# A change to a kernel

A Trainium2 kernel in Tile for eight cores. Each change is traced through the code before it is run; then its result is given, and at the end why.

## The inputs

From the reference program:

~~~python
kernel_name = 'mk_adj_resnorm_d2_adj_r2_654072'
~~~

The reference program's inputs, by name, type and shape, before any split over the cores:

~~~text
x: bfloat16 [64, 128, 64]
adj: bfloat16 [64, 128, 128]
L0_gnn_W1: bfloat16 [150, 64]
L0_gnn_b1: bfloat16 [64]
L0_gnn_W2: bfloat16 [64, 64]
L0_gnn_b2: bfloat16 [64]
L1_gnn_weight: bfloat16 [4, 1, 64, 64]
L1_gnn_bias: bfloat16 [1, 1, 64]
~~~

## The kernel

This version passes the check below. Parts that the changes do not touch are left out, as marked.

~~~python
import numpy as np
import ml_dtypes
from concourse import bass, mybir
F32 = mybir.dt.float32
BF = mybir.dt.bfloat16
F16 = mybir.dt.float16
ACT = mybir.ActivationFunctionType
ALU = mybir.AluOpType
AX = mybir.AxisListType
LN2 = float(np.log(2.0))
G = 8
THR = (-1.0, 8.0, 12.0, 16.0, 24.0, 32.0, 1.0e9)
def input_shard_spec():
    c = ("core_a", "core_b", "hbm")
    return {"x": (c, None, None), "adj": (c, None, None)}
def _bf(a):
    return np.asarray(a, np.float32).astype(ml_dtypes.bfloat16)
def _consts():
    ident = np.eye(128, dtype=np.float32)
    i64 = np.zeros((128, 64), np.float32)
    i64[np.arange(128), np.arange(128) % 64] = 1
    tri = (np.arange(128)[:, None] < np.arange(128)[None, :]).astype(np.float32)
    ones = np.ones((128, 128), np.float32)
# ... lines 24 to 40 left out
    carg = carg.reshape(64, 2560)
    cb = _bf(np.concatenate([ident, i64, tri, ones, row0], 1))
    selg = np.zeros((128, 1024), np.float16)
    for g in range(8):
        selg[g, g * 128:(g + 1) * 128] = 1
    iota = np.tile(np.arange(512, dtype=np.float16), (128, 1))
    ch = np.concatenate([np.eye(128, dtype=np.float16), iota, selg], 1)
    cf = np.zeros((128, 184), np.float32)
    k = np.arange(150, dtype=np.float64)
    e0 = np.exp(-0.1 * k * k)
# ... lines 51 to 61 left out
class _Own:
    def __init__(self, pool, suffix):
        self.pool, self.suffix = pool, suffix
    def tile(self, shape, dtype, name):
        return self.pool.tile(shape, dtype, name=name + self.suffix)
def kernel(tc, ins, outs):
    nc = tc.nc
    V, S, P, T, D = nc.vector, nc.scalar, nc.gpsimd, nc.tensor, nc.sync
# ... lines 70 to 72 left out
    ch_d = nc.inline_tensor(chn, name="ch_tab")
    cf_d = nc.inline_tensor(cfn, name="cf_tab")
    with (
        tc.sbuf_pool(name="cst", bufs=1) as cst,
        tc.sbuf_pool(name="wk", bufs=1) as wk,
        tc.sbuf_pool(name="rot", bufs=3) as rot,
# ... lines 79 to 83 left out
    ):
        bank = (bk0, bk1, bk2, bk3)
        fl = lambda t: t.rearrange("p a f -> p (a f)")
        mm = lambda o, l, r, st: T.matmul(o, lhsT=l, rhs=r, start=st, stop=False, skip_group_check=True)
        A = wk.tile([128, G, 128], BF, name="A")
        ld = lambda e, a, b: e.dma_start(out=A[:, a:b, :], in_=ins["adj"][a:b].rearrange("g n m -> n g m"))
        CB = cst.tile([128, cbn.shape[1]], BF, name="CB")
        CA = cst.tile([128, 20, 128], BF, name="CA")
        CF = cst.tile([128, cfn.shape[1]], F32, name="CF")
        CH = cst.tile([128, chn.shape[1]], F16, name="CH")
# ... lines 94 to 96 left out
        D.dma_start(out=CB[:, 0:128], in_=cb_d[:, 0:128])
# ... lines 98 to 100 left out
        D.dma_start(out=CF[:, 32:88], in_=cf_d[:, 32:88])
        D.dma_start(out=CB[:, 192:448], in_=cb_d[:, 192:448])
        D.dma_start(out=CH[:, 128:640], in_=ch_d[:, 128:640])
        lca(D, 16, 20)
        D.dma_start(out=CF[:, 0:32], in_=cf_d[:, 0:32])
        D.dma_start(out=CF[:, 88:184], in_=cf_d[:, 88:184])
        DS = wk.tile([128, 7, 128], BF, name="DS")
        WZ = wk.tile([128, 384], BF, name="WZ")
# ... lines 109 to 112 left out
        warm = pbig.tile([128, 2, 512], F32, name="warm", tag="big")
        for i in range(10):
            T.matmul(warm[:, i % 2, 0:384], lhsT=WZ[:, 0:128], rhs=WZ[:], start=True, stop=True)
        FI = wk.tile([128, 7, 8], BF, name="FI")
        c8 = wk.tile([128, 8], BF, name="c8")
        V.memset(c8[:], 8.0)
        W1b = cst.tile([128, 2, 128], BF, name="W1b")
        P.memset(W1b[:], 0.0)
        ident = CB[:, 0:128]
        I64 = CB[:, 128:192]
        tri = CB[:, 192:320]
        ones = CB[:, 320:448]
        row0 = CB[:, 448:576]
        ident16 = CH[:, 0:128]
        iota16 = CH[:, 128:640]
        selg = lambda g: CH[0:8, 640 + 128 * g:768 + 128 * g]
        sq = [wk.tile([128, 16], F32, name=f"sq{c}") for c in range(7)]
        TS = [wk.tile([128, 128], BF, name=f"TS{c}") for c in range(7)]
        pTs = [None] * 7
        def clamp(out, src, E=V):
            E.tensor_scalar(out=out, in0=src, scalar1=-4.0, scalar2=19.0, op0=ALU.max, op1=ALU.min)
        def square(c, E=V):
            d = DS[:, c, 32:48]
            E.tensor_tensor(out=sq[c][:], in0=d, in1=d, op=ALU.mult)
            E.tensor_tensor(out=DS[:, c, 0:16], in0=d, in1=d, op=ALU.mult)
        def low(c, E=V):
            E.tensor_tensor(out=DS[:, c, 16:32], in0=sq[c][:], in1=DS[:, c, 0:16], op=ALU.subtract)
        def turn(c):
            pTs[c] = bank[(0, 1, 2, 3, 1, 2, 3)[c]].tile([128, 128], BF, name=f"pT{c}", tag="b")
            T.transpose(out=pTs[c][:], in_=DS[:, c, :], identity=ident)
        def store(c):
            V.tensor_copy(out=TS[c][:], in_=pTs[c][:])
        top8 = wk.tile([128, G, 8], BF, name="top8")
        A8 = wk.tile([128, G, 128], BF, name="A8")
# ... lines 147 to 150 left out
        NB = 7
        width = [512] * 6 + [384]
        EA = wk.tile([128, NB, 4, 512], BF, name="EA")
        EB = wk.tile([128, NB, 512], BF, name="EB")
        held = {}
        def arg(c, j):
            pa = held[c, j] = pbig.tile([128, 2, 512], F32, name="pa", tag="big")
            for i in range(width[c] // 128):
                for h in range(2):
                    T.matmul(pa[:, h, 128 * i:128 * i + 128], lhsT=CA[:, 4 * (2 * j + h) + i, :], rhs=TS[c][:],
                             start=True, stop=True, skip_group_check=True)
        def ex(c, j):
            n = width[c]
            S.activation(out=EA[:, c, 2 * j:2 * j + 2, 0:n], in_=held[c, j][:, :, 0:n], func=ACT.Exp)
        def arg_tail(cs):
            pb = held[cs] = pbig.tile([128, 2, 512], F32, name="pb", tag="big")
            for u, c in enumerate(cs):
                for i in range(width[c] // 128):
                    T.matmul(pb[:, u, 128 * i:128 * i + 128], lhsT=CA[:, 16 + i, :], rhs=TS[c][:],
                             start=True, stop=True, skip_group_check=True)
        def ex_tail(cs):
            n = max(width[c] for c in cs)
            S.activation(out=EB[:, cs[0]:cs[-1] + 1, 0:n], in_=held[cs][:, 0:len(cs), 0:n], func=ACT.Exp)
        D.dma_start(out=CH[:, 0:128], in_=ch_d[:, 0:128])
        D.dma_start(out=CH[0:8, 640:1664], in_=ch_d[0:8, 640:1664])
        D.dma_start(out=CB[:, 128:192], in_=cb_d[:, 128:192])
        D.dma_start(out=CB[:, 448:], in_=cb_d[:, 448:])
        W1a = cst.tile([128, 64], BF, name="W1a")
        D.dma_start(out=W1a[:], in_=ins["L0_gnn_W1"][0:128, :])
        W1c = cst.tile([22, 64], BF, name="W1c")
        D.dma_start(out=W1c[:], in_=ins["L0_gnn_W1"][128:150, :])
        for q in range(4):
            D.dma_start(out=W1b[32 * q:32 * q + 22, q // 2, 64 * (q % 2):64 * (q % 2) + 64], in_=ins["L0_gnn_W1"][128:150, :])
        b1 = cst.tile([128, 1], BF, name="b1")
        b2 = cst.tile([128, 1], BF, name="b2")
        W2 = cst.tile([128, 64], BF, name="W2")
        WL = cst.tile([128, 4, 64], BF, name="WL")
# ... lines 188 to 191 left out
        b2r = cst.tile([1, 64], BF, name="b2r")
        D.dma_start(out=b2r[:], in_=ins["L0_gnn_b2"][:].rearrange("(o f) -> o f", o=1))
        X = wk.tile([128, G, 64], BF, name="X")
        D.dma_start(out=X[:], in_=ins["x"][:, :, :].rearrange("g n c -> n g c"))
        for h in (0, 64):
            D.dma_start(out=WL[h:h + 64, :, :], in_=ins["L1_gnn_weight"][:, 0, :, :].rearrange("k c o -> c k o"))
        bL = cst.tile([1, 64], BF, name="bL")
        D.dma_start(out=bL[:], in_=ins["L1_gnn_bias"][0, :, :])
        def hidden(c):
            n = width[c]
            pH = held["h", c] = pbig.tile([128, 2, 512], F32, name="pH", tag="big")
            for j in range(2):
                for h in range(2):
                    T.matmul(pH[64 * h:64 * h + 64, j, 0:n], lhsT=W1a[:], rhs=EA[:, c, 2 * j + h, 0:n], start=True, stop=False)
            for j in range(2):
                T.matmul(pH[:, j, 0:n], lhsT=W1b[64 * j:64 * j + 64, j, :], rhs=EB[64 * j:64 * j + 64, c, 0:n], start=False, stop=True)
        def hidden_act(c):
            n = width[c]
            h1 = held["h1", c] = wk.tile([128, 2, 512], BF, name=f"h1_{c}")
            S.activation(out=h1[:, :, 0:n], in_=held["h", c][:, :, 0:n], func=ACT.Softplus, bias=b1f[:])
        def feat(c):
            n = width[c]
            pG = held["g", c] = pbig.tile([128, 2, 512], F32, name="pG", tag="big")
            for j in range(2):
                for h in range(2):
                    T.matmul(pG[64 * j:64 * j + 64, h, 0:n], lhsT=W2[64 * h:64 * h + 64, :], rhs=held["h1", c][64 * h:64 * h + 64, j, 0:n],
                             start=True, stop=True)
        def feat_act(c):
            n = width[c]
            w2 = held["w", c] = wk.tile([128, 2, 512], BF, name=f"w2_{c}")
            S.activation(out=w2[:, :, 0:n], in_=held["g", c][:, :, 0:n], func=ACT.Softplus, bias=b2f[:])
        with tc.manual_schedule(engines={mybir.EngineType.Activation, mybir.EngineType.PE, mybir.EngineType.DVE, mybir.EngineType.Pool}):
            junk = rot.tile([128, 128], BF, name="junk")
            junkv = wk.tile([128, 16, 128], BF, name="junkv")
            deg = wk.tile([128, G], F32, name="deg")
            for g in range(4):
                S.activation(out=junk[:], in_=A[:, g, :], func=ACT.Sign, accum_out=deg[:, g:g + 1])
            cnt = lambda g: V.tensor_scalar(out=junkv[:, g, :], in0=A[:, g, :], scalar1=0.0, scalar2=None, op0=ALU.is_gt, op1=ALU.add,
                                            accum_out=deg[:, g:g + 1])
            sdeg = wk.tile([128, G], F32, name="sdeg")
# ... lines 232 to 251 left out
            dF = wk.tile([128, 6, 8], BF, name="dF")
# ... lines 253 to 257 left out
            pP = bk0.tile([128, 6, 8], F32, name="pP", tag="b")
# ... lines 259 to 265 left out
            dP = wk.tile([128, 6, 8], F32, name="dP")
            V.tensor_tensor(out=dP[:], in0=pP[:], in1=dF[:], op=ALU.mult)
            tot(0), tot(1)
            pos = wk.tile([128, 8], F32, name="pos")
# ... lines 270 to 274 left out
            PG = wk.tile([128, G, 512], BF, name="PG")
            pA = bk0.tile([128, 4, 128], F32, name="pA", tag="b")
            def onehot(g):
                (P if g in (6, 7) else V).tensor_scalar(out=PG[:, g, :], in0=iota16, scalar1=pos[:, g:g + 1], scalar2=None, op0=ALU.is_equal)
            def gather(g):
                for b in range(4):
                    mm(pA[:, b, :], PG[:, g, 128 * b:128 * b + 128], A8[:, g, :], g == 0 and b == 0)
# ... lines 282 to 284 left out
            gather(0)
            onehot(2), mr(3), onehot(3), store(3)
            arg_tail((0, 1))
            ex_tail((0, 1))
            gather(1), gather(2)
            mr(4), onehot(4), mr(5), onehot(5)
            arg(2, 0)
            ex(2, 0)
            gather(3), gather(4)
            mr(6), mr(7)
            pos16 = wk.tile([128, 8], F16, name="pos16")
            V.tensor_copy(out=pos16[:], in_=pos[:])
            arg(2, 1)
            ex(2, 1)
            gather(5), gather(6), gather(7)
            pp = bk2.tile([8, 128], F16, name="pp", tag="b")
# ... lines 301 to 303 left out
            over = wk.tile([128, 7, 8], BF, name="over")
            under = wk.tile([128, G, 128], BF, name="under")
            V.memset(over[:, 6, :], 0.0)
            V.tensor_scalar(out=under[:], in0=A[:], scalar1=0.0, scalar2=None, op0=ALU.is_lt, op1=ALU.add, accum_out=over[:, 6, 0:1])
            W1af = cst.tile([128, 64], F32, name="W1af")
            P.tensor_copy(out=W1af[:], in_=W1a[:])
            W1cf = cst.tile([22, 64], F32, name="W1cf")
            P.tensor_copy(out=W1cf[:], in_=W1c[:])
            W2f = cst.tile([64, 2, 64], F32, name="W2f")
            P.tensor_copy(out=W2f[:], in_=W2[0:64, :].unsqueeze(1).to_broadcast([64, 2, 64]))
            b1f = cst.tile([128, 1], F32, name="b1f")
            P.tensor_copy(out=b1f[:], in_=b1[:])
            onesf = cst.tile([64, 128], F32, name="onesf")
            P.memset(onesf[:], 1.0)
            b2p = cst.tile([1, 64], F32, name="b2p")
            P.tensor_copy(out=b2p[:], in_=b2r[:])
            WD = cst.tile([128, 4, 128], BF, name="WD")
            P.memset(WD[:], 0.0)
            bLr = cst.tile([128, 2, 64], BF, name="bLr")
            P.memset(bLr[:], 0.0)
            sd1 = wk.tile([128, G], F32, name="sd1")
            V.tensor_scalar(out=sd1[:], in0=sdeg[:], scalar1=1e-37, scalar2=None, op0=ALU.max)
            gt0 = wk.tile([128, G], F32, name="gt0")
            V.tensor_scalar(out=gt0[:], in0=sdeg[:], scalar1=0.0, scalar2=-1.0, op0=ALU.is_gt, op1=ALU.mult)
            dpw = wk.tile([128, G], F32, name="dpw")
            P.tensor_tensor(out=dpw[:], in0=sd1[:], in1=CF[:, 9:17], op=ALU.pow)
            ndinv = wk.tile([128, G], F32, name="ndinv")
            P.tensor_tensor(out=ndinv[:], in0=dpw[:], in1=gt0[:], op=ALU.mult)
            Sd = wk.tile([128, G, 64], F32, name="Sd")
            dinv = wk.tile([128, G], F32, name="dinv")
            Bn = wk.tile([128, G, 128], BF, name="Bn")
            for h in range(2):
                P.tensor_tensor(out=Bn[:, 4 * h:4 * h + 4, :], in0=A[:, 4 * h:4 * h + 4, :],
                                in1=ndinv[:, 4 * h:4 * h + 4].unsqueeze(2).to_broadcast([128, 4, 128]), op=ALU.mult)
            ez = wk.tile([128, G], F32, name="ez")
            V.tensor_scalar(out=ez[:], in0=sdeg[:], scalar1=0.0, scalar2=-1.0, op0=ALU.is_equal, op1=ALU.mult)
            V.tensor_scalar(out=ez[:], in0=ez[:], scalar1=1.0, scalar2=None, op0=ALU.add)
            dg = wk.tile([128, G, 128], BF, name="dg")
            P.tensor_tensor(out=dg[:], in0=ident.unsqueeze(1).to_broadcast([128, 8, 128]),
                            in1=ez[:].unsqueeze(2).to_broadcast([128, 8, 128]), op=ALU.mult)
            P.memset(Sd[:], 1.0 - 128.0 * LN2)
            arg(3, 0)
            ex(3, 0)
# ... lines 347 to 350 left out
            rk = wk.tile([128, 4, 8], BF, name="rk")
            for b in range(4):
                V.max(out=rk[:, b, :], in_=pA[:, b, :])
            deep = wk.tile([128, 6, 8], BF, name="deep")
            Aw = wk.tile([128, 128], BF, name="Aw")
# ... lines 356 to 371 left out
            posT = wk.tile([8, 128], F16, name="posT")
            V.tensor_copy(out=posT[:], in_=pp[:])
            keepwarm = bk0.tile([128, 384], F32, name="keepwarm", tag="b")
            def hot(n):
                for _ in range(n):
                    T.matmul(keepwarm[:], lhsT=WZ[:, 0:128], rhs=WZ[:], start=True, stop=True)
# ... lines 378 to 387 left out
            V.tensor_scalar(out=dinv[:], in0=ndinv[:], scalar1=-1.0, scalar2=None, op0=ALU.mult)
            LT = wk.tile([128, G, 128], BF, name="LT")
            Ln = wk.tile([128, G, 128], BF, name="Ln")
            L2 = wk.tile([128, G, 128], BF, name="L2")
            L3 = wk.tile([128, G, 128], BF, name="L3")
            half = lambda h: range(4 * h, 4 * h + 4)
            def flip(h, src, name):
                pB = held[name, h] = bank[h].tile([128, 4, 128], BF, name=f"{name}{h}", tag="b")
                for j, g in enumerate(half(h)):
                    T.transpose(out=pB[:, j, :], in_=src[:, g, :], identity=ident)
            def lap(h):
                for j, g in enumerate(half(h)):
                    V.scalar_tensor_tensor(out=LT[:, g, :], in0=held["pB", h][:, j, :], scalar=dinv[:, g:g + 1],
                                           in1=dg[:, g, :], op0=ALU.mult, op1=ALU.add)
            def power(h, src):
                p2 = held["p2", h] = bank[h].tile([128, 4, 128], F32, name=f"p2{h}", tag="b")
                for j, g in enumerate(half(h)):
                    T.matmul(p2[:, j, :], lhsT=Ln[:, g, :], rhs=src[:, g, :], start=True, stop=True, skip_group_check=True)
            def keep(h, dst, name):
                V.tensor_copy(out=dst[:, 4 * h:4 * h + 4, :], in_=held[name, h][:])
            nxt(2)
            V.tensor_scalar(out=over[:, 5, :], in0=deg[:], scalar1=64.0, scalar2=None, op0=ALU.is_gt)
            cw = wk.tile([128, 5, 8], F32, name="cw")
# ... lines 411 to 417 left out
            arg_tail((4, 5))
            hot(3)
# ... lines 420 to 422 left out
            z0 = wk.tile([64, 1], F32, name="z0")
            b2f = cst.tile([128, 1], F32, name="b2f")
            for a in range(2):
                clamp(dv[64 * a:64 * a + 64, :, 0], deep[0:64, 1, 4 * a:4 * a + 4])
            nxt(3), deal(0)
            drop(3), deal(1)
            nxt(4)
            drop(4), deal(2)
            nxt(5), deal(3)
            posb = wk.tile([128, 1024], F16, name="posb")
            def spread(h):
                pq = bk3.tile([128, 512], F32, name="pq", tag="b")
                for g in range(4):
                    T.matmul(pq[:, 128 * g:128 * g + 128], lhsT=selg(4 * h + g), rhs=posT[:], start=True, stop=True)
                V.tensor_copy(out=posb[:, 512 * h:512 * h + 512], in_=pq[:])
            TSd = wk.tile([128, 128], BF, name="TSd")
            DSd = wk.tile([128, 128], BF, name="DSd")
            EAd = wk.tile([128, 5, 512], BF, name="EAd")
            sqd = wk.tile([128, 16], F32, name="sqd")
            P.memset(DSd[:], 0.0)
            P.memset(DSd[:, 48:51], 1.0)
            def dense(i0):
                one = lambda name: bk2.tile([128, 512], F32, name=name, tag="b")
                for c in range(4):
                    clamp(DSd[:, 32:48].rearrange("p (j g k) -> p g j k", j=2, g=2),
                          A[:, 2 * c:2 * c + 2, bass.ds(i0, 8)].rearrange("p g (j k) -> p g j k", j=2))
                    d = DSd[:, 32:48]
                    V.tensor_tensor(out=sqd[:], in0=d, in1=d, op=ALU.mult)
                    V.tensor_tensor(out=DSd[:, 0:16], in0=d, in1=d, op=ALU.mult)
                    V.tensor_tensor(out=DSd[:, 16:32], in0=sqd[:], in1=DSd[:, 0:16], op=ALU.subtract)
                    pt = bk2.tile([128, 128], BF, name="ptd", tag="b")
                    T.transpose(out=pt[:], in_=DSd[:], identity=ident)
                    V.tensor_copy(out=TSd[:], in_=pt[:])
                    for q in range(5):
                        pa = one("pad")
                        for i in range(4):
                            T.matmul(pa[:, 128 * i:128 * i + 128], lhsT=CA[:, 4 * q + i, :], rhs=TSd[:], start=True, stop=True, skip_group_check=True)
                        S.activation(out=EAd[:, q, :], in_=pa[:], func=ACT.Exp)
                    hd = rot.tile([128, 2, 512], BF, name="hd")
                    for j in range(2):
                        ph = one("phd")
                        for h in range(2):
                            T.matmul(ph[64 * h:64 * h + 64, :], lhsT=W1a[:], rhs=EAd[:, 2 * j + h, :], start=True, stop=False)
                        T.matmul(ph[:], lhsT=W1b[64 * j:64 * j + 64, j, :], rhs=EAd[64 * j:64 * j + 64, 4, :], start=False, stop=True)
                        S.activation(out=hd[:, j, :], in_=ph[:], func=ACT.Softplus, bias=b1f[:])
                    wd = rot.tile([128, 2, 512], BF, name="wd")
                    for h in range(2):
                        pg = one("pgd")
                        for j in range(2):
                            T.matmul(pg[64 * j:64 * j + 64, :], lhsT=W2[64 * h:64 * h + 64, :], rhs=hd[64 * h:64 * h + 64, j, :], start=True, stop=True)
                        S.activation(out=wd[:, h, :], in_=pg[:], func=ACT.Softplus, bias=b2f[:])
                    ac = bk2.tile([128, 2, 64], F32, name="acd", tag="b")
                    for k in range(4):
                        for h in range(2):
                            mm(ac[:, h, :], wd[:, h, 128 * k:128 * k + 128], I64, k == 0 and h == 0)
                    V.tensor_tensor(out=Sd[:, 2 * c:2 * c + 2, :], in0=Sd[:, 2 * c:2 * c + 2, :], in1=ac[:], op=ALU.add)
            square(6), low(6)
            turn(6)
            store(6)
            arg(6, 0)
            ex(6, 0)
            spread(0)
            arg(6, 1)
            ex(6, 1)
            arg_tail((6,))
            pf = bk2.tile([128, 57], F32, name="pf", tag="b")
            mm(pf[:, 56:57], fl(W2f[:]), CF[0:64, 2:3], True)
            mm(pf[:, 0:56], ones, fl(over[:]), False)
            ex_tail((6,))
            V.tensor_tensor(out=b2f[:], in0=pf[:, 56:57], in1=b2[:], op=ALU.add)
            pfs = wk.tile([128, 1], F32, name="pfs")
            V.tensor_reduce(out=pfs[:], in_=pf[:, 0:56], axis=AX.X, op=ALU.add)
            flag = wk.tile([128, 1], mybir.dt.int32, name="flag")
            V.tensor_scalar(out=flag[:], in0=pfs[:], scalar1=0.5, scalar2=None, op0=ALU.is_gt)
            nf = wk.tile([128, 1], F32, name="nf")
            V.tensor_scalar(out=nf[:], in0=pfs[:], scalar1=0.5, scalar2=None, op0=ALU.is_lt)
            I64n = wk.tile([128, 64], BF, name="I64n")
            V.tensor_scalar(out=I64n[:], in0=I64, scalar1=nf[:], scalar2=None, op0=ALU.mult)
            spread(1)
            PT = wk.tile([128, 4, 1024], BF, name="PT")
            def spot(b, E=V):
                E.tensor_scalar(out=PT[:, b, :], in0=posb[:], scalar1=CF[:, 5 + b:6 + b], scalar2=None, op0=ALU.is_equal)
            flip(0, Bn, "pB")
            lap(0)
            flip(1, Bn, "pB")
            p0 = bk3.tile([64, 1], F32, name="p0", tag="b")
            T.matmul(p0[:], lhsT=W1af[:], rhs=CF[:, 0:1], start=True, stop=False)
            T.matmul(p0[:], lhsT=W1cf[:], rhs=CF[0:22, 1:2], start=False, stop=True)
            ET = mybir.EngineType
            run = nc.values_load(flag[0:1, 0:1], engines=[ET.Activation, ET.PE, ET.DVE, ET.Pool, ET.SP], min_val=0, max_val=1)
            with tc.If(run > 0):
                with tc.For_i(0, 128, 8) as i0:
                    dense(i0)
            hidden(4)
            hidden_act(4)
            hidden(5)
            hidden_act(5)
            S.activation(out=z0[:], in_=p0[:], func=ACT.Softplus, bias=b1f[0:64, :])
            lap(1)
            flip(0, LT, "pN")
            keep(0, Ln, "pN")
            feat(4)
            feat_act(4)
            z0b = wk.tile([64, 128], F32, name="z0b")
            V.tensor_scalar(out=z0b[:], in0=onesf[:], scalar1=z0[:], scalar2=-LN2, op0=ALU.mult, op1=ALU.add)
            flip(1, LT, "pN")
            keep(1, Ln, "pN")
            hidden(6)
            hidden_act(6)
            p1 = bk3.tile([128, 64], F32, name="p1", tag="b")
            T.matmul(p1[:], lhsT=z0b[:], rhs=W2f[:, 0, :], start=True, stop=False)
            T.matmul(p1[:], lhsT=onesf[0:1, :], rhs=b2p[:], start=False, stop=True)
            power(0, LT)
            keep(0, L2, "p2")
            feat(5)
            feat_act(5)
            f0 = wk.tile([128, 64], F32, name="f0")
            S.activation(out=f0[:], in_=p1[:], func=ACT.Softplus)
            power(1, LT)
            keep(1, L2, "p2")
            spot(0), spot(1), spot(2), spot(3, P)
            WC = cst.tile([128, 4, 64], BF, name="WC")
            P.tensor_tensor(out=WC[:, 0, :], in0=WL[:, 0, :], in1=WL[:, 2, :], op=ALU.subtract)
            w3t = cst.tile([128, 64], F32, name="w3t")
# ... lines 547 to 553 left out
            ce = wk.tile([128, 8], F32, name="ce")
# ... lines 555 to 558 left out
            EE = wk.tile([128, G, 64], F32, name="EE")
            V.tensor_tensor(out=EE[:], in0=ce[:].unsqueeze(2).to_broadcast([128, 8, 64]),
                            in1=f0[:].unsqueeze(1).to_broadcast([128, 8, 64]), op=ALU.mult)
            Eh = wk.tile([128, G, 64], BF, name="Eh")
            V.tensor_tensor(out=EE[:], in0=EE[:], in1=Sd[:], op=ALU.add)
            V.tensor_copy(out=Eh[:], in_=EE[:])
            El = wk.tile([128, G, 64], BF, name="El")
            V.tensor_tensor(out=El[:], in0=EE[:], in1=Eh[:], op=ALU.subtract)
            accC = bk3.tile([128, 4, 64], F32, name="accC", tag="b")
            hidden(0)
            hidden_act(0)
# ... lines 570 to 573 left out
            feat(6)
            feat_act(6)
# ... lines 576 to 580 left out
            hidden(1)
            hidden_act(1)
            power(0, L2)
            keep(0, L3, "p2")
# ... lines 585 to 587 left out
            for j in range(2):
                for a in range(2):
                    mm(accC[0:64, 0, :], w6[:, j, 64 * a:64 * a + 64], I64, False)
                for a in range(8):
                    mm(accC[0:32, 0, :], w6[:, j, 128 + 32 * a:160 + 32 * a], I64, False)
            power(1, L2)
            sC = wk.tile([128, 4, 64], BF, name="sC")
            V.tensor_scalar(out=sC[:], in0=accC[:], scalar1=nf[:], scalar2=None, op0=ALU.mult)
            keep(1, L3, "p2")
            mine = wk.tile([128, G, 64], BF, name="mine")
            class Pair:
                def __init__(self, c):
                    self.c = c
                    self.gs = slice(2 * c, 2 * c + 2)
                    self.own = _Own(wk, f"_{c}")
                def first(self):
                    c = self.c
                    self.acc = bank[c].tile([128, 2, 64], F32, name="acc", tag="b")
                    for j in range(2):
                        for b in range(4):
                            g = 2 * c + j
                            mm(self.acc[:, j, :], PT[:, b, 128 * g:128 * g + 128], sC[:, b, :], j == 0 and b == 0)
                    for e in (Eh, El):
                        mm(fl(self.acc[:]), ident, fl(e[:, self.gs, :]), False)
                def red(self):
                    for k in range(4):
                        for j in range(2):
                            mm(self.acc[:, j, :], held["w", self.c][:, j, 128 * k:128 * k + 128], I64n[:], False)
                def stats(self, src, which):
                    st = self.own.tile([128, 2, 6], F32, name=f"st{which}")
                    mv = self.own.tile([128, 2, 2], F32, name=f"mv{which}")
                    ve = self.own.tile([128, 2], F32, name=f"ve{which}")
                    rs = self.own.tile([128, 2], F32, name=f"rs{which}")
                    for j in range(2):
                        V.bn_stats(out=st[:, j, :], in_=src[:, j, :])
                    for j in range(2):
                        V.bn_aggr(out=mv[:, j, :], in_=st[:, j, :])
                    V.tensor_scalar(out=ve[:], in0=mv[:, :, 1], scalar1=1e-5, scalar2=None, op0=ALU.add)
                    P.tensor_tensor(out=rs[:], in0=ve[:], in1=CF[:, 17:19], op=ALU.pow)
                    self.mv, self.rs = mv, rs
                def prod(self):
                    self.xp = self.own.tile([128, 2, 64], F32, name="xp")
                    V.tensor_tensor(out=self.xp[:], in0=self.acc[:], in1=X[:, self.gs, :], op=ALU.mult)
                def norm1(self):
                    self.x1b = self.own.tile([128, 2, 64], BF, name="x1b")
                    for j in range(2):
                        V.tensor_scalar(out=self.x1b[:, j, :], in0=self.xp[:, j, :], scalar1=self.mv[:, j, 0:1],
                                        scalar2=self.rs[:, j:j + 1], op0=ALU.subtract, op1=ALU.mult)
                    self.pX = bank[self.c].tile([128, 128], BF, name="pX", tag="b")
                    T.transpose(out=self.pX[:], in_=fl(self.x1b[:]), identity=ident)
                def xT_(self):
                    self.xT = self.own.tile([128, 128], BF, name="xT")
                    V.tensor_copy(out=self.xT[:], in_=self.pX[:])
                    if self.c >= 2:
                        pZ = pbig.tile([128, 2, 512], F32, name="pZ", tag="big")
                        self.pU, self.po = pZ[:, 0, 0:384], pZ[:, 1, 0:128]
                    else:
                        self.pU = bank[self.c].tile([128, 384], F32, name="pU", tag="b")[:]
                    T.matmul(self.pU, lhsT=self.xT[:], rhs=fl(WD[:, 1:4, :]), start=True, stop=True, skip_group_check=True)
                def ucopy(self):
                    self.U = self.own.tile([128, 3, 2, 64], BF, name="U")
                    Uf = self.U[:].rearrange("p k j f -> p (k j f)")
                    if self.c >= 2:
                        S.activation(out=Uf, in_=self.pU, func=ACT.Identity)
                    else:
                        V.tensor_copy(out=Uf, in_=self.pU)
                def cheb(self):
                    if self.c < 2:
                        self.po = bank[self.c].tile([128, 128], F32, name="po", tag="b")[:]
                    mm(self.po, self.xT[:], WD[:, 0, :], True)
                    mm(self.po, row0, fl(bLr[:]), False)
                    mm(self.po, ident, fl(self.x1b[:]), False)
                    for kk, Lk in enumerate((LT, L2, L3)):
                        for j in range(2):
                            mm(self.po[:, 64 * j:64 * j + 64], Lk[:, 2 * self.c + j, :], self.U[:, kk, j, :], False)
                    self.pv = self.po.rearrange("p (j f) -> p j f", j=2)
                def out_stats(self):
                    self.stats(self.pv, 1)
                def norm2(self, js=(0, 1), eng="a"):
                    if eng == "a":
                        nm = self.own.tile([128, 2], F32, name="nm")
                        V.scalar_tensor_tensor(out=nm[:], in0=self.mv[:, :, 0], scalar=-1.0, in1=self.rs[:], op0=ALU.mult, op1=ALU.mult)
                    for j in js:
                        o = mine[:, 2 * self.c + j, :]
                        if eng == "a":
                            S.activation(out=o, in_=self.pv[:, j, :], func=ACT.Identity, scale=self.rs[:, j:j + 1], bias=nm[:, j:j + 1])
                        else:
                            V.tensor_scalar(out=o, in0=self.pv[:, j, :], scalar1=self.mv[:, j, 0:1], scalar2=self.rs[:, j:j + 1],
                                            op0=ALU.subtract, op1=ALU.mult)
            p = [Pair(c) for c in range(4)]
            s1 = lambda q: (q.prod(), q.stats(q.xp, 0))
            hidden(2)
            hidden_act(2)
            p[0].first()
            feat(1)
            feat_act(1)
            p[0].red()
            s1(p[0])
            hidden(3)
            hidden_act(3)
            p[1].first(), p[2].first(), p[3].first()
            p[0].norm1()
            feat(2)
            feat_act(2)
            p[1].red()
            p[0].xT_()
            s1(p[1])
            feat(3)
            feat_act(3)
            p[0].ucopy()
# ... lines 698 to 723 left out
        recv = [wk.tile([128, 8, 64 * (b - a)], BF, name=f"every{a}") for a, b in parts]
# ... lines 725 to 735 left out
~~~

## The check

Each version is built for the chip and then run in the instruction-level simulator with its race detector on. The run must end, and the outputs must be finite and agree with the reference within bounds. A version can fail by a data race, a semaphore race, a deadlock, NaN or inf, wrong values, a read of memory that it has not written, or a refusal by the build. The simulator fills memory that was never written with NaN and refuses most reads of bytes that still belong to an earlier tile. Tile gives a tile its slot at its first write; tiles of one tag take their slots in the order in which the code first writes them, while other ready work may be reordered; a deadlock over slots is found when the kernel is built. The race detector takes semaphore waits and drains, with what follows from them, as order. Queue order serves between TensorE's matmuls and transposes, except in the row-tile case below; on another engine it does not order a compute instruction's write after an earlier compute instruction's read, whatever the distance. It also counts as data races, when nothing orders them, two engines on one PSUM bank and 32-partition quadrant, reads included; two matmuls from different row tiles of one tiling mode into one bank and quadrant; and two Pool instructions in which different Q7 cores both read or both write the same 16 partitions, the cores being counted from each operand's start partition. A wait on an engine's compute instruction covers its earlier compute instructions. Most reads of SBUF or PSUM bytes last written under another tensor's name are refused, padding included.

## Change 1, to the kernel above

~~~diff
--- before.py
+++ after.py
@@ -40,11 +40,8 @@
                 carg[48:51, blk, col] = quad[:, ks]
     carg = carg.reshape(64, 2560)
     cb = _bf(np.concatenate([ident, i64, tri, ones, row0], 1))
-    selg = np.zeros((128, 1024), np.float16)
-    for g in range(8):
-        selg[g, g * 128:(g + 1) * 128] = 1
     iota = np.tile(np.arange(512, dtype=np.float16), (128, 1))
-    ch = np.concatenate([np.eye(128, dtype=np.float16), iota, selg], 1)
+    ch = np.concatenate([np.eye(128, dtype=np.float16), iota], 1)
     cf = np.zeros((128, 184), np.float32)
     k = np.arange(150, dtype=np.float64)
     e0 = np.exp(-0.1 * k * k)
@@ -72,6 +69,7 @@
     ca_d = nc.inline_tensor(can, name="ca_tab")
     ch_d = nc.inline_tensor(chn, name="ch_tab")
     cf_d = nc.inline_tensor(cfn, name="cf_tab")
+    pos_d = nc.dram_tensor("pos_d", [8, 128], F16)
     with (
         tc.sbuf_pool(name="cst", bufs=1) as cst,
         tc.sbuf_pool(name="wk", bufs=1) as wk,
@@ -125,7 +123,6 @@
         row0 = CB[:, 448:576]
         ident16 = CH[:, 0:128]
         iota16 = CH[:, 128:640]
-        selg = lambda g: CH[0:8, 640 + 128 * g:768 + 128 * g]
         sq = [wk.tile([128, 16], F32, name=f"sq{c}") for c in range(7)]
         TS = [wk.tile([128, 128], BF, name=f"TS{c}") for c in range(7)]
         pTs = [None] * 7
@@ -172,7 +169,6 @@
             n = max(width[c] for c in cs)
             S.activation(out=EB[:, cs[0]:cs[-1] + 1, 0:n], in_=held[cs][:, 0:len(cs), 0:n], func=ACT.Exp)
         D.dma_start(out=CH[:, 0:128], in_=ch_d[:, 0:128])
-        D.dma_start(out=CH[0:8, 640:1664], in_=ch_d[0:8, 640:1664])
         D.dma_start(out=CB[:, 128:192], in_=cb_d[:, 128:192])
         D.dma_start(out=CB[:, 448:], in_=cb_d[:, 448:])
         W1a = cst.tile([128, 64], BF, name="W1a")
@@ -226,6 +222,9 @@
             deg = wk.tile([128, G], F32, name="deg")
             for g in range(4):
                 S.activation(out=junk[:], in_=A[:, g, :], func=ACT.Sign, accum_out=deg[:, g:g + 1])
+            under = wk.tile([128, G, 128], BF, name="under")
+            below = wk.tile([128, 1], F32, name="below")
+            S.activation(out=under[:], in_=A[:], func=ACT.Relu, scale=-1.0, accum_out=below[:])
             cnt = lambda g: V.tensor_scalar(out=junkv[:, g, :], in0=A[:, g, :], scalar1=0.0, scalar2=None, op0=ALU.is_gt, op1=ALU.add,
                                             accum_out=deg[:, g:g + 1])
             sdeg = wk.tile([128, G], F32, name="sdeg")
@@ -282,29 +281,43 @@
             onehot(6), onehot(7)
             onehot(0), onehot(1), store(2)
             turn(3)
+            arg_tail((0, 1))
+            ex_tail((0, 1))
             gather(0)
             onehot(2), mr(3), onehot(3), store(3)
-            arg_tail((0, 1))
-            ex_tail((0, 1))
+            arg(2, 0)
+            ex(2, 0)
             gather(1), gather(2)
             mr(4), onehot(4), mr(5), onehot(5)
-            arg(2, 0)
-            ex(2, 0)
-            gather(3), gather(4)
+            arg(2, 1)
+            ex(2, 1)
             mr(6), mr(7)
+            gather(3), gather(6)
+            arg(3, 0)
+            ex(3, 0)
+            gather(4), gather(5), gather(7)
             pos16 = wk.tile([128, 8], F16, name="pos16")
             V.tensor_copy(out=pos16[:], in_=pos[:])
-            arg(2, 1)
-            ex(2, 1)
-            gather(5), gather(6), gather(7)
             pp = bk2.tile([8, 128], F16, name="pp", tag="b")
             T.transpose(out=pp[:], in_=pos16[:], identity=ident16)
             for g in range(2, G):
                 tot(g)
-            over = wk.tile([128, 7, 8], BF, name="over")
-            under = wk.tile([128, G, 128], BF, name="under")
-            V.memset(over[:, 6, :], 0.0)
-            V.tensor_scalar(out=under[:], in0=A[:], scalar1=0.0, scalar2=None, op0=ALU.is_lt, op1=ALU.add, accum_out=over[:, 6, 0:1])
+            over = wk.tile([128, 8, 8], BF, name="over")
+            V.memset(over[:, 7, :], 0.0)
+            sd1 = wk.tile([128, G], F32, name="sd1")
+            V.tensor_scalar(out=sd1[:], in0=sdeg[:], scalar1=1e-37, scalar2=None, op0=ALU.max)
+            gt0 = wk.tile([128, G], F32, name="gt0")
+            V.tensor_scalar(out=gt0[:], in0=sdeg[:], scalar1=0.0, scalar2=-1.0, op0=ALU.is_gt, op1=ALU.mult)
+            dpw = wk.tile([128, G], F32, name="dpw")
+            P.tensor_tensor(out=dpw[:], in0=sd1[:], in1=CF[:, 9:17], op=ALU.pow)
+            ndinv = wk.tile([128, G], F32, name="ndinv")
+            P.tensor_tensor(out=ndinv[:], in0=dpw[:], in1=gt0[:], op=ALU.mult)
+            Sd = wk.tile([128, G, 64], F32, name="Sd")
+            dinv = wk.tile([128, G], F32, name="dinv")
+            Bn = wk.tile([128, G, 128], BF, name="Bn")
+            for h in range(2):
+                P.tensor_tensor(out=Bn[:, 4 * h:4 * h + 4, :], in0=A[:, 4 * h:4 * h + 4, :],
+                                in1=ndinv[:, 4 * h:4 * h + 4].unsqueeze(2).to_broadcast([128, 4, 128]), op=ALU.mult)
             W1af = cst.tile([128, 64], F32, name="W1af")
             P.tensor_copy(out=W1af[:], in_=W1a[:])
             W1cf = cst.tile([22, 64], F32, name="W1cf")
@@ -321,29 +334,7 @@
             P.memset(WD[:], 0.0)
             bLr = cst.tile([128, 2, 64], BF, name="bLr")
             P.memset(bLr[:], 0.0)
-            sd1 = wk.tile([128, G], F32, name="sd1")
-            V.tensor_scalar(out=sd1[:], in0=sdeg[:], scalar1=1e-37, scalar2=None, op0=ALU.max)
-            gt0 = wk.tile([128, G], F32, name="gt0")
-            V.tensor_scalar(out=gt0[:], in0=sdeg[:], scalar1=0.0, scalar2=-1.0, op0=ALU.is_gt, op1=ALU.mult)
-            dpw = wk.tile([128, G], F32, name="dpw")
-            P.tensor_tensor(out=dpw[:], in0=sd1[:], in1=CF[:, 9:17], op=ALU.pow)
-            ndinv = wk.tile([128, G], F32, name="ndinv")
-            P.tensor_tensor(out=ndinv[:], in0=dpw[:], in1=gt0[:], op=ALU.mult)
-            Sd = wk.tile([128, G, 64], F32, name="Sd")
-            dinv = wk.tile([128, G], F32, name="dinv")
-            Bn = wk.tile([128, G, 128], BF, name="Bn")
-            for h in range(2):
-                P.tensor_tensor(out=Bn[:, 4 * h:4 * h + 4, :], in0=A[:, 4 * h:4 * h + 4, :],
-                                in1=ndinv[:, 4 * h:4 * h + 4].unsqueeze(2).to_broadcast([128, 4, 128]), op=ALU.mult)
-            ez = wk.tile([128, G], F32, name="ez")
-            V.tensor_scalar(out=ez[:], in0=sdeg[:], scalar1=0.0, scalar2=-1.0, op0=ALU.is_equal, op1=ALU.mult)
-            V.tensor_scalar(out=ez[:], in0=ez[:], scalar1=1.0, scalar2=None, op0=ALU.add)
-            dg = wk.tile([128, G, 128], BF, name="dg")
-            P.tensor_tensor(out=dg[:], in0=ident.unsqueeze(1).to_broadcast([128, 8, 128]),
-                            in1=ez[:].unsqueeze(2).to_broadcast([128, 8, 128]), op=ALU.mult)
             P.memset(Sd[:], 1.0 - 128.0 * LN2)
-            arg(3, 0)
-            ex(3, 0)
             arg(3, 1)
             ex(3, 1)
             arg_tail((2, 3))
@@ -371,6 +362,9 @@
             low(5)
             posT = wk.tile([8, 128], F16, name="posT")
             V.tensor_copy(out=posT[:], in_=pp[:])
+            D.dma_start(out=pos_d[:, :], in_=posT[:])
+            posb = wk.tile([128, 1024], F16, name="posb")
+            D.dma_start(out=posb[:], in_=pos_d[:, :].rearrange("g p -> (g p)").partition_broadcast(128))
             keepwarm = bk0.tile([128, 384], F32, name="keepwarm", tag="b")
             def hot(n):
                 for _ in range(n):
@@ -385,7 +379,6 @@
             hot(2)
             ex(5, 0)
             drop(1)
-            V.tensor_scalar(out=dinv[:], in0=ndinv[:], scalar1=-1.0, scalar2=None, op0=ALU.mult)
             LT = wk.tile([128, G, 128], BF, name="LT")
             Ln = wk.tile([128, G, 128], BF, name="Ln")
             L2 = wk.tile([128, G, 128], BF, name="L2")
@@ -398,7 +391,7 @@
             def lap(h):
                 for j, g in enumerate(half(h)):
                     V.scalar_tensor_tensor(out=LT[:, g, :], in0=held["pB", h][:, j, :], scalar=dinv[:, g:g + 1],
-                                           in1=dg[:, g, :], op0=ALU.mult, op1=ALU.add)
+                                           in1=ident, op0=ALU.mult, op1=ALU.add)
             def power(h, src):
                 p2 = held["p2", h] = bank[h].tile([128, 4, 128], F32, name=f"p2{h}", tag="b")
                 for j, g in enumerate(half(h)):
@@ -406,6 +399,8 @@
             def keep(h, dst, name):
                 V.tensor_copy(out=dst[:, 4 * h:4 * h + 4, :], in_=held[name, h][:])
             nxt(2)
+            V.tensor_scalar(out=over[:, 6, :], in0=sdeg[:], scalar1=0.0, scalar2=None, op0=ALU.is_le)
+            V.tensor_scalar(out=over[:, 7, 0:1], in0=below[:], scalar1=0.0, scalar2=None, op0=ALU.is_gt)
             V.tensor_scalar(out=over[:, 5, :], in0=deg[:], scalar1=64.0, scalar2=None, op0=ALU.is_gt)
             cw = wk.tile([128, 5, 8], F32, name="cw")
             V.tensor_tensor(out=cw[:], in0=pos[:].unsqueeze(1).to_broadcast([128, 5, 8]),
@@ -415,8 +410,9 @@
             arg(5, 1)
             hot(2)
             ex(5, 1)
+            flip(0, Bn, "pB")
             arg_tail((4, 5))
-            hot(3)
+            flip(1, Bn, "pB")
             ex_tail((4, 5))
             dv = DS[:, 6, 32:48].rearrange("p (q i) -> p q i", i=4)
             deal = lambda a: clamp(dv[32 * a:32 * a + 32, :, 1:3], deep[0:32, 2 + a, :].rearrange("p (q i) -> p q i", i=2))
@@ -424,23 +420,17 @@
             b2f = cst.tile([128, 1], F32, name="b2f")
             for a in range(2):
                 clamp(dv[64 * a:64 * a + 64, :, 0], deep[0:64, 1, 4 * a:4 * a + 4])
-            nxt(3), deal(0)
-            drop(3), deal(1)
-            nxt(4)
-            drop(4), deal(2)
-            nxt(5), deal(3)
-            posb = wk.tile([128, 1024], F16, name="posb")
-            def spread(h):
-                pq = bk3.tile([128, 512], F32, name="pq", tag="b")
-                for g in range(4):
-                    T.matmul(pq[:, 128 * g:128 * g + 128], lhsT=selg(4 * h + g), rhs=posT[:], start=True, stop=True)
-                V.tensor_copy(out=posb[:, 512 * h:512 * h + 512], in_=pq[:])
             TSd = wk.tile([128, 128], BF, name="TSd")
             DSd = wk.tile([128, 128], BF, name="DSd")
             EAd = wk.tile([128, 5, 512], BF, name="EAd")
             sqd = wk.tile([128, 16], F32, name="sqd")
             P.memset(DSd[:], 0.0)
             P.memset(DSd[:, 48:51], 1.0)
+            def isolate():
+                ez = wk.tile([128, G], F32, name="ez")
+                V.tensor_scalar(out=ez[:], in0=sdeg[:], scalar1=0.0, scalar2=-1.0, op0=ALU.is_equal, op1=ALU.mult)
+                for g in range(G):
+                    V.scalar_tensor_tensor(out=LT[:, g, :], in0=ident, scalar=ez[:, g:g + 1], in1=LT[:, g, :], op0=ALU.mult, op1=ALU.add)
             def dense(i0):
                 one = lambda name: bk2.tile([128, 512], F32, name=name, tag="b")
                 for c in range(4):
@@ -476,71 +466,44 @@
                         for h in range(2):
                             mm(ac[:, h, :], wd[:, h, 128 * k:128 * k + 128], I64, k == 0 and h == 0)
                     V.tensor_tensor(out=Sd[:, 2 * c:2 * c + 2, :], in0=Sd[:, 2 * c:2 * c + 2, :], in1=ac[:], op=ALU.add)
+            nxt(3), deal(0)
+            drop(3), deal(1)
+            nxt(4)
+            drop(4), deal(2)
+            nxt(5), deal(3)
             square(6), low(6)
             turn(6)
+            V.tensor_scalar(out=dinv[:], in0=ndinv[:], scalar1=-1.0, scalar2=None, op0=ALU.mult)
             store(6)
             arg(6, 0)
             ex(6, 0)
-            spread(0)
+            pf = bk2.tile([128, 65], F32, name="pf", tag="b")
+            mm(pf[:, 64:65], fl(W2f[:]), CF[0:64, 2:3], True)
+            mm(pf[:, 0:64], ones, fl(over[:]), False)
+            pfs = wk.tile([128, 1], F32, name="pfs")
+            flag = wk.tile([128, 1], mybir.dt.int32, name="flag")
+            nf = wk.tile([128, 1], F32, name="nf")
+            I64n = wk.tile([128, 64], BF, name="I64n")
+            lap(0)
             arg(6, 1)
             ex(6, 1)
-            arg_tail((6,))
-            pf = bk2.tile([128, 57], F32, name="pf", tag="b")
-            mm(pf[:, 56:57], fl(W2f[:]), CF[0:64, 2:3], True)
-            mm(pf[:, 0:56], ones, fl(over[:]), False)
-            ex_tail((6,))
-            V.tensor_tensor(out=b2f[:], in0=pf[:, 56:57], in1=b2[:], op=ALU.add)
-            pfs = wk.tile([128, 1], F32, name="pfs")
-            V.tensor_reduce(out=pfs[:], in_=pf[:, 0:56], axis=AX.X, op=ALU.add)
-            flag = wk.tile([128, 1], mybir.dt.int32, name="flag")
+            V.tensor_reduce(out=pfs[:], in_=pf[:, 0:64], axis=AX.X, op=ALU.add)
             V.tensor_scalar(out=flag[:], in0=pfs[:], scalar1=0.5, scalar2=None, op0=ALU.is_gt)
-            nf = wk.tile([128, 1], F32, name="nf")
+            V.tensor_tensor(out=b2f[:], in0=pf[:, 64:65], in1=b2[:], op=ALU.add)
             V.tensor_scalar(out=nf[:], in0=pfs[:], scalar1=0.5, scalar2=None, op0=ALU.is_lt)
-            I64n = wk.tile([128, 64], BF, name="I64n")
             V.tensor_scalar(out=I64n[:], in0=I64, scalar1=nf[:], scalar2=None, op0=ALU.mult)
-            spread(1)
+            lap(1)
             PT = wk.tile([128, 4, 1024], BF, name="PT")
             def spot(b, E=V):
                 E.tensor_scalar(out=PT[:, b, :], in0=posb[:], scalar1=CF[:, 5 + b:6 + b], scalar2=None, op0=ALU.is_equal)
-            flip(0, Bn, "pB")
-            lap(0)
-            flip(1, Bn, "pB")
+            arg_tail((6,))
+            ex_tail((6,))
             p0 = bk3.tile([64, 1], F32, name="p0", tag="b")
             T.matmul(p0[:], lhsT=W1af[:], rhs=CF[:, 0:1], start=True, stop=False)
             T.matmul(p0[:], lhsT=W1cf[:], rhs=CF[0:22, 1:2], start=False, stop=True)
-            ET = mybir.EngineType
-            run = nc.values_load(flag[0:1, 0:1], engines=[ET.Activation, ET.PE, ET.DVE, ET.Pool, ET.SP], min_val=0, max_val=1)
-            with tc.If(run > 0):
-                with tc.For_i(0, 128, 8) as i0:
-                    dense(i0)
-            hidden(4)
-            hidden_act(4)
-            hidden(5)
-            hidden_act(5)
-            S.activation(out=z0[:], in_=p0[:], func=ACT.Softplus, bias=b1f[0:64, :])
-            lap(1)
-            flip(0, LT, "pN")
-            keep(0, Ln, "pN")
-            feat(4)
-            feat_act(4)
-            z0b = wk.tile([64, 128], F32, name="z0b")
-            V.tensor_scalar(out=z0b[:], in0=onesf[:], scalar1=z0[:], scalar2=-LN2, op0=ALU.mult, op1=ALU.add)
-            flip(1, LT, "pN")
-            keep(1, Ln, "pN")
-            hidden(6)
-            hidden_act(6)
-            p1 = bk3.tile([128, 64], F32, name="p1", tag="b")
-            T.matmul(p1[:], lhsT=z0b[:], rhs=W2f[:, 0, :], start=True, stop=False)
-            T.matmul(p1[:], lhsT=onesf[0:1, :], rhs=b2p[:], start=False, stop=True)
-            power(0, LT)
-            keep(0, L2, "p2")
-            feat(5)
-            feat_act(5)
-            f0 = wk.tile([128, 64], F32, name="f0")
-            S.activation(out=f0[:], in_=p1[:], func=ACT.Softplus)
-            power(1, LT)
-            keep(1, L2, "p2")
-            spot(0), spot(1), spot(2), spot(3, P)
+            rewarm = bk2.tile([128, 384], F32, name="rewarm", tag="b")
+            for _ in range(3):
+                T.matmul(rewarm[:], lhsT=WZ[:, 0:128], rhs=WZ[:], start=True, stop=True)
             WC = cst.tile([128, 4, 64], BF, name="WC")
             P.tensor_tensor(out=WC[:, 0, :], in0=WL[:, 0, :], in1=WL[:, 2, :], op=ALU.subtract)
             w3t = cst.tile([128, 64], F32, name="w3t")
@@ -551,6 +514,45 @@
             for h in (0, 64):
                 P.tensor_copy(out=WD[h:h + 64, :, h:h + 64], in_=WC[h:h + 64, :, :])
             P.tensor_copy(out=bLr[0:1], in_=bL[:].unsqueeze(1).to_broadcast([1, 2, 64]))
+            spot(0, P), spot(1, P), spot(2, P), spot(3, P)
+            ET = mybir.EngineType
+            run = nc.values_load(flag[0:1, 0:1], engines=[ET.Activation, ET.PE, ET.DVE, ET.Pool, ET.SP], min_val=0, max_val=1)
+            with tc.If(run > 0):
+                isolate()
+                with tc.For_i(0, 128, 8) as i0:
+                    dense(i0)
+            hidden(4)
+            hidden_act(4)
+            flip(0, LT, "pN")
+            flip(1, LT, "pN")
+            keep(0, Ln, "pN")
+            keep(1, Ln, "pN")
+            hidden(5)
+            hidden_act(5)
+            power(0, LT)
+            S.activation(out=z0[:], in_=p0[:], func=ACT.Softplus, bias=b1f[0:64, :])
+            keep(0, L2, "p2")
+            feat(4)
+            feat_act(4)
+            power(1, LT)
+            keep(1, L2, "p2")
+            z0b = wk.tile([64, 128], F32, name="z0b")
+            V.tensor_scalar(out=z0b[:], in0=onesf[:], scalar1=z0[:], scalar2=-LN2, op0=ALU.mult, op1=ALU.add)
+            hidden(6)
+            hidden_act(6)
+            power(0, L2)
+            keep(0, L3, "p2")
+            feat(5)
+            feat_act(5)
+            p1 = bk3.tile([128, 64], F32, name="p1", tag="b")
+            T.matmul(p1[:], lhsT=z0b[:], rhs=W2f[:, 0, :], start=True, stop=False)
+            T.matmul(p1[:], lhsT=onesf[0:1, :], rhs=b2p[:], start=False, stop=True)
+            hidden(0)
+            hidden_act(0)
+            power(1, L2)
+            keep(1, L3, "p2")
+            f0 = wk.tile([128, 64], F32, name="f0")
+            S.activation(out=f0[:], in_=p1[:], func=ACT.Softplus)
             ce = wk.tile([128, 8], F32, name="ce")
             V.tensor_tensor(out=cw[:], in0=cw[:], in1=CF[:, 104:144].rearrange("p (t g) -> p t g", t=5), op=ALU.mult)
             V.tensor_reduce(out=ce[:], in_=cw[:].rearrange("p t g -> p g t"), axis=AX.X, op=ALU.add)
@@ -564,36 +566,33 @@
             V.tensor_copy(out=Eh[:], in_=EE[:])
             El = wk.tile([128, G, 64], BF, name="El")
             V.tensor_tensor(out=El[:], in0=EE[:], in1=Eh[:], op=ALU.subtract)
+            feat(6)
+            feat_act(6)
             accC = bk3.tile([128, 4, 64], F32, name="accC", tag="b")
-            hidden(0)
-            hidden_act(0)
             w4 = held["w", 4]
             for k in range(4):
                 for j in range(2):
                     mm(accC[:, j:4:2, :], w4[:, j, 128 * k:128 * k + 128], ident, k == 0 and j == 0)
-            feat(6)
-            feat_act(6)
+            hidden(1)
+            hidden_act(1)
             w5 = held["w", 5]
             for k in range(4):
                 mm(accC[:, 0, :], w5[:, 0, 128 * k:128 * k + 128], I64, False)
             for k in range(4):
                 mm(fl(accC[:, 0:2, :]), w5[:, 1, 128 * k:128 * k + 128], ident, False)
-            hidden(1)
-            hidden_act(1)
-            power(0, L2)
-            keep(0, L3, "p2")
             feat(0)
             feat_act(0)
             w6 = held["w", 6]
+            hidden(2)
+            hidden_act(2)
             for j in range(2):
                 for a in range(2):
                     mm(accC[0:64, 0, :], w6[:, j, 64 * a:64 * a + 64], I64, False)
+            for j in range(2):
                 for a in range(8):
                     mm(accC[0:32, 0, :], w6[:, j, 128 + 32 * a:160 + 32 * a], I64, False)
-            power(1, L2)
             sC = wk.tile([128, 4, 64], BF, name="sC")
             V.tensor_scalar(out=sC[:], in0=accC[:], scalar1=nf[:], scalar2=None, op0=ALU.mult)
-            keep(1, L3, "p2")
             mine = wk.tile([128, G, 64], BF, name="mine")
             class Pair:
                 def __init__(self, c):
@@ -676,24 +675,23 @@
                                             op0=ALU.subtract, op1=ALU.mult)
             p = [Pair(c) for c in range(4)]
             s1 = lambda q: (q.prod(), q.stats(q.xp, 0))
-            hidden(2)
-            hidden_act(2)
-            p[0].first()
             feat(1)
             feat_act(1)
+            hidden(3)
+            hidden_act(3)
+            p[0].first()
             p[0].red()
             s1(p[0])
-            hidden(3)
-            hidden_act(3)
-            p[1].first(), p[2].first(), p[3].first()
-            p[0].norm1()
             feat(2)
             feat_act(2)
+            p[1].first()
             p[1].red()
-            p[0].xT_()
-            s1(p[1])
             feat(3)
             feat_act(3)
+            p[2].first(), p[3].first()
+            p[0].norm1()
+            s1(p[1])
+            p[0].xT_()
             p[0].ucopy()
             p[0].cheb()
             p[1].norm1()
~~~

### Trace

1. The hunks in order.
- `_consts`: `selg` goes, and `ch` narrows from 1664 to 640 columns.
- `pos_d`, DRAM [8,128] F16, is new. The `selg` lambda and its DMA go.
- A ScalarE Relu of `A` fills `under` and `below`.
- `arg`/`ex`/`gather` are reordered. `over` becomes [128,8,8]. The `sd1`..`Bn` block moves up, and `ez`/`dg` go.
- `posT` goes to `pos_d` and back into `posb`; `spread` and `hot(3)` go.
- `lap` takes `ident`; `isolate` is added inside the If.
- `pf` becomes [128,65]; both `flip(…, Bn)` and `lap` calls move before the If; `rewarm` is added in `bk2`.
- All four `spot` calls go to Pool. The tail (`hidden`, `feat`, `power`, `accC`, `Pair`) is reordered.

2. `CH`. Its width comes from `chn.shape[1]`. The DMAs left are `CH[:, 128:640]` and `CH[:, 0:128]`, which cover 640 columns. `ident16` and `iota16` stay in them. `_consts` is partly left out, but the printed concatenation gives 128+512. Every printed user of `selg` is removed.

3. `under`/`below`. `func=ACT.Relu, scale=-1.0` gives max(-a,0), and `accum_out=below[:]` is an fp32 [128,1] sum, positive exactly when some entry is negative. The Trainium skill says the affine is applied before the lookup and that the accumulator adds fp32 results along the free dim. `over[:, 7, :]` is memset first; then column 0 takes `is_gt` of `below`. The other seven stay zero. Rows 5 and 6 are written after `nxt(2)`. The writers of rows 0 to 4 lie in partly omitted lines, but `nxt(3)`..`nxt(5)` still precede the `pf` matmuls.

4. `pf`. The first matmul has start=True on column 64 and clears the bank's bits. The second, without it, writes columns 0:64, whose bits are clear, so it overwrites. `fl(over[:])` has 64 columns, matching. `pfs` reduces 0:64 and `b2f` reads 64:65: the indices agree.

5. The gathers. Is the start flag still first? `g == 0 and b == 0` holds in `gather(0)`, first in PE order. Then 1, 2, 3, 6, 4, 5, 7 follow: eight distinct groups. `mr(6), mr(7)` are written ahead of `gather(6)`, `onehot(6)` and `onehot(7)` earlier still. `arg(3, 0)` needs `TS[3]`, stored by `store(3)` above it; its old copy is deleted, so slot (3,0) is filled once.

6. Moved `Bn`. `sd1` reads `sdeg` after the loop `for g in range(2, G): tot(g)`. On Pool, `dpw`, `ndinv` and `Bn` follow in order, with dependencies tracked. `dinv` is written after `turn(6)`, ahead of `lap(0)`. `P.memset(Sd[:]…)` still precedes both the dense add and `EE`.

7. Bank 0 and bank 1 slots. Could the early flips cycle? `keepwarm` last appears in `hot(2)` before `flip(0, Bn, "pB")`; no `hot` is printed afterwards. `pT4` in bank 1 was drained by `store(4)` before its `arg` calls. `pB0` ends with `lap(0)` and `pB1` with `lap(1)`, both before the pN tiles. Then bank 0 runs pN0, p20 from `LT`, p20 from `L2`, `acc`, each preceded by its `keep`. Bank 1 does the same; `power(1, LT)` precedes `power(1, L2)` with `keep(1, L2)` between. No cycle follows.

8. Bank 2: `pf` is read by the reduce and by `b2f`, both written in V's order before `rewarm` is needed; `rewarm` has no reader, so it frees after its third matmul. Dense and `p[2].first()` come next. Bank 3: `pT6`, `p0` (read by `z0`), `p1` (read by `f0`), `accC` (read by `sC`), then `p[3].first()`. `f0` sits on ScalarE after `hidden_act(0)`; PE reaches `accC` after `feat(6)`, and `feat_act(6)` follows `f0` without needing `accC`. This closes.

9. The big tag. The order is hidden 4, 5, feat 4, hidden 6, feat 5, hidden 0, feat 6, hidden 1, feat 0, hidden 2, feat 1, hidden 3, feat 2, feat 3. Each writer is followed by its own activation, and each `feat(c)` has `hidden_act(c)` earlier. First trip: `feat(4)` can take the slot freed by `hidden_act(4)`. `w4`, `w5` and `w6` exist before the `accC` matmuls. `p[0].red` follows `feat_act(0)`, and `p[1].red` follows `feat_act(1)`.

10. The Laplacian diagonal. Formerly `dg` was ident times (1 minus isolated). Now `lap` adds `ident` and `isolate` adds ident times -1 where `sdeg == 0`. `over[:, 6, :]` is 1 where `sdeg <= 0`, so any isolated node raises the flag and the If runs. `isolate` follows both `lap` calls and precedes `flip(0, LT, "pN")`. `sdeg < 0` keeps the identity, as `ez` is 0. `isolate` runs once, outside the For. When it runs, `nf` is 0 and dense supplies `Sd`: the same values as an overflow.

11. `posb`. `spread` copied `posT` row g to all partitions, columns 128g..128g+127. The flattened `"g p -> (g p)"` gives index 128g+p: row 0 at 0..127, row 3 at 384..511, row 7 at 896..1023. Values stay F16. `posT` has 8 partitions, `pos_d` has 8 rows: all 1024 elements are written before they are read back.

12. Is the DRAM read-back ordered? Both DMAs go from `D`, and the Trainium skill says one queue does not order a read behind an earlier DMA's write; the first completion semaphore is needed. The code gives no explicit wait, so Tile's read-after-write edge on `pos_d` must place it. Write and read both name that tensor over its full range, and Tile generates the semaphores by access history. A raw DRAM tensor instead of a pool tile leaves some doubt.

13. Pool `spot`. `tensor_scalar` with `is_equal` on SBUF operands already ran there as `spot(3, P)`. Each block `PT[:, b, :]` is separate, cores keep their partitions, and no PSUM is touched. All four precede the If, and `posb`'s DMAs are earlier in the program, so the branch does not hold them back.

14. Weighing: slots, accumulation bits and values close. SBUF shrinks with `dg` and the `CH` columns. The riskiest access is `posb` reading `pos_d` in DRAM, closed by the dependency between the two `D.dma_start` lines on the same tensor. Forecast: it passes, the remaining doubt being a race on `pos_d`.

Verdict before the run: it passes the check (chance of passing: 77 in 100).

### Result

The version passed the check.

## Why change 1 passed

A near version deadlocked:

~~~text
concourse.bass_interp.DeadlockException: Deadlock detected!
Tile pB0_569 (needed by I-570, InstMatmult from kernel.py::390) is waiting for a slot of tag 'b' of pool 'b0' (bufs=1); all of that tag's slots are held by keepwarm_515.
If the tiles on a line above must be live at the same time, raise bufs= for their tag or give some of them another tag.
Core 0, ins I-571, InstMatmult from kernel.py::390 deadlocked waiting for instruction I-570, InstMatmult from kernel.py::390 to start in instruction I-571
Core 0, ins I-572, InstMatmult from kernel.py::390 deadlocked waiting for instruction I-570, InstMatmult from kernel.py::390 to start in instruction I-572
[cut]
~~~

From that version to this one:

~~~diff
--- before.py
+++ after.py
@@ -414,5 +414,4 @@
             arg_tail((4, 5))
             flip(1, Bn, "pB")
-            hot(1)
             ex_tail((4, 5))
             dv = DS[:, 6, 32:48].rearrange("p (q i) -> p q i", i=4)
~~~

The code decides it through one slot. `keepwarm = bk0.tile(…, tag="b")` and the `pB0` that `flip(0, Bn, "pB")` takes from `bank[0]` share tag `b` of pool `b0`, which the message gives as bufs=1. `pB0` can be given the slot only after the last access to `keepwarm`. Here that is the `hot(2)` after `arg(5, 1)`, ahead of `flip(0, Bn, "pB")` in PE order; the old `hot(3)` is gone, and no later `hot` is printed.

The near version differs only by `hot(1)` after `flip(1, Bn, "pB")`. That matmul writes `keepwarm` again, so the tile stays live past `flip(0, …)`. PE is in `manual_schedule`, so the transpose into `pB0` stands before the matmul that would end `keepwarm`, and each needs the other first. The message agrees: `pB0_569` waits for the slot held by `keepwarm_515`, with I-571 and I-572 queued behind I-570.

In the parent kernel `hot(3)` was harmless: `flip(0, Bn, "pB")` came much later, after `store(6)`.

The replacement warm-up, `rewarm`, lies in `bk2` and is a fresh tile. `pf` has had its reads by `pfs` and `b2f` written by then. Chip: not run.

The trace in hindsight. The forecast was right. Step 7 decided it: "`keepwarm` last appears in `hot(2)` before `flip(0, Bn, "pB")`" is the exact condition that the near version breaks. Step 14 ranked the `pos_d` read-back as riskiest instead; the near run shows the bank 0 slot was one line from a deadlock. One clause of step 1 is wrong: both `flip(…, Bn)` calls and `lap(0)` already stood before the If, and only `lap(1)` crosses it. 

Step 12 rested on a guess that Tile orders the two DMAs on a raw DRAM tensor; the pass settles that for the simulator, while the chip is not run. Steps 3 and 7 leaned on left-out lines, for rows 0 to 4 of `over` and for `store(4)`. The pass also leaves no sign of trouble in the `isolate` diagonal and the Pool `spot` calls, though whether the test's inputs enter the If is not shown.

To carry over. When a tile's user moves earlier on a manually scheduled engine, find the last access, write-only warm-up matmuls included, of every earlier tile of the same single-slot tag, and check that it stands before the new tile's first write.
